# A change to a kernel

A Trainium2 kernel in raw Bass. Each change is traced through the code before it is run; then its result is given, and at the end why.

## The inputs

From the reference program:

~~~python
kernel_name = 'mk_seq_preln_d2_jaxref_r8_5cf0f2'
~~~

The reference program's inputs, by name, type and shape:

~~~text
L0_attn_x: float32 [1, 2048, 128]
L0_attn_w_qkv: float32 [384, 128]
L0_attn_w_out: float32 [128, 128]
L0_attn_gamma: float32 [128]
L0_attn_beta: float32 [128]
L0_ffn_W_r: float32 [128, 128]
L0_ffn_W_k: float32 [128, 128]
L0_ffn_W_v: float32 [128, 128]
L0_ffn_mu_r: float32 [128]
L0_ffn_mu_k: float32 [128]
L1_attn_Wq: float32 [128, 128]
L1_attn_Wk: float32 [128, 128]
L1_attn_Wv: float32 [128, 128]
L1_attn_Wp: float32 [128, 128]
L1_attn_bp: float32 [128]
L1_ffn_router_w: float32 [16, 128]
L1_ffn_correction_bias: float32 [16]
L1_ffn_gate_w: float32 [16, 128, 32]
L1_ffn_up_w: float32 [16, 128, 32]
L1_ffn_down_w: float32 [16, 32, 128]
L1_ffn_shared_gate_w: float32 [256, 128]
L1_ffn_shared_up_w: float32 [256, 128]
L1_ffn_shared_down_w: float32 [128, 256]
~~~

## The kernel

This version passes the check below. Parts that the changes do not touch are left out, as marked.

~~~python
from contextlib import ExitStack
import concourse.bass as bass
import numpy as np
from concourse import mybir
F32 = mybir.dt.float32
BF16 = mybir.dt.bfloat16
U32 = mybir.dt.uint32
ALU = mybir.AluOpType
ACT = mybir.ActivationFunctionType
AX = mybir.AxisListType
P = 128
T, C = 2048, 128
NT = T // P
H, HD = 16, 8
PAD = 16
CHUNK = 512
NC = T // CHUNK
TPC = CHUNK // P
EPS = 1e-5
HIGH, MID, LOW = range(3)
PAIRS = [(HIGH, HIGH), (HIGH, MID), (HIGH, LOW), (MID, HIGH), (MID, MID), (LOW, HIGH)]
RUNS = [[(0, 3, HIGH, 0), (3, 2, MID, 0), (5, 1, LOW, 0)], [(0, 3, HIGH, 1), (3, 2, HIGH, 1), (5, 1, HIGH, 0)]]
ROW_BIAS = HD * len(PAIRS)
ROW_MAX = ROW_BIAS + 3
ROW_PAD = ROW_MAX + 3
KR = 96
WK = PAD + T + PAD
HALF = 16
QB = P - 2 * HALF
NB = -(-T // QB)
G = 4
HG = H // G
VC = HD + 1
SECOND_HALF = (PAD + T // 2 - P) // QB + 1
ADD_LAG, STAT_LAG, NORM_LAG, TURN_LAG, KEEP_LAG = 3, 6, 7, 10, 9
FIRST_UNIT = list(range(0, 32, 2)) + list(range(1, 32, 2))
MASKED = -1e30
A_BANKS = (0, 1, 7)
LAST_BANKS = (4, 5, 0, 1)
E, TOPK, EG, TOPG, HE, HS = 16, 4, 4, 2, 32, 256
MT_R = E * HE // P
MT_S = HS // P
MT = MT_R + MT_S
EARLY = 14
MT_ORDER = list(range(MT_R, MT)) + list(range(MT_R))
class Count:
    def __init__(self, eng, sem, base=0):
        self.eng, self.sem, self.n = eng, sem, base
    def up(self, ins):
        ins.then_inc(self.sem, 1)
        self.n = self.n + 1
    def settle(self):
        self.eng.wait_ge(self.sem, self.n)
def build(nc, a, out):
    ctx = ExitStack()
    with ctx:
        def sb(name, shape, dt=F32):
            return ctx.enter_context(nc.sbuf_tensor(name, shape, dt))
        def sem(name):
            return ctx.enter_context(nc.semaphore(name))
        QA = sb("QA", [P, H, T], BF16)
        KA = sb("KA", [P, H, WK], BF16)
        X = sb("X", [P, NT, C])
        big = sb("big", [P, G * T])
        OT = big[:, :].rearrange("p (g n) -> p g n", g=G)
        q_parts = big[:, 0:3 * T // 2].bitcast(BF16).rearrange("p (i n) -> p i n", i=3)
        k_parts = big[:, 3 * T // 2:3 * (T + WK) // 2].bitcast(BF16).rearrange("p (i n) -> p i n", i=3)
        V = sb("V", [P, NB, H, VC])
        V1 = V[:, 0:NT, :, :]
        ring = sb("ring", [P, 8 * CHUNK + 64])
        PR = ring[:, 0:8 * CHUNK].rearrange("p (b n) -> p b n", b=8)
        XT = ring[:, 0:WK]
        xhat = ring[:, WK:WK + 2 * CHUNK].rearrange("p (b t c) -> p b t c", b=2, t=TPC)
        resid = ring[:, WK + 2 * CHUNK:WK + 4 * CHUNK].rearrange("p (b n) -> p b n", b=2)
        masked = ring[0:QB, 4 * CHUNK:8 * CHUNK].rearrange("p (b h n) -> p b h n", b=G, h=HG)
        vflat = V[:, :, :, :].rearrange("p a b c -> p (a b c)")
        mix = vflat[:, 0:6 * CHUNK].rearrange("p (b n) -> p b n", b=6)
        On = vflat[:, 0:2 * C].rearrange("p (b c) -> p b c", b=2)
        OnT = vflat[:, 2 * C:4 * C].rearrange("p (b c) -> p b c", b=2)
        wqkv = [sb("wqkv0", [P, 3 * C]), sb("wqkv1", [P, 3 * C])]
        wo = [sb("wo0", [P, C]), sb("wo1", [P, C])]
        wmix = sb("wmix", [P, 3, C])
        vecs = sb("vecs", [P, 6])
        GAMMA, BETA, MU_R, MU_K, OM_R, OM_K = (vecs[:, i:i + 1] for i in range(6))
        ident = sb("ident", [P, P])
        identb = sb("identb", [P, P], BF16)
        maskA = sb("maskA", [QB, P])
        maskB = sb("maskB", [P, HG, QB], BF16)
        bp = sb("bp", [P, C])
        half = sb("half", [P, TPC])
        stats = sb("stats", [P, TPC, 6])
        mv = sb("mv", [P, NT, 2])
        rs = sb("rs", [P, NT])
        rs1 = sb("rs1", [P, NT])
        tmp4 = sb("tmp4", [P, 3, NT])
        shift = rs1
        rawmax = sb("rawmax", [P, 2, 32])
        block_max = rawmax[0:QB, :, :].rearrange("p a b -> p (a b)")[:, 0:3 * H].rearrange("p (b h) -> p b h", b=3)
        rowmax = sb("rowmax", [P, 16])
        negres = sb("negres", [P, 16])
        mparts = sb("mparts", [P, P], BF16)
        zero16 = sb("zero16", [P, 16])
        minus_max = sb("minus_max", [P, 16])
        mrow = sb("mrow", [48, P], BF16)
        rz = sb("rz", [P, 2, H])
        qaf = QA[:, :, :].rearrange("p h n -> p (h n)").bitcast(F32)
        gate = qaf[:, 0:512]
        upw = qaf[:, 512:1024]
        down = qaf[:, 1024:1536].rearrange("p (m c) -> p m c", m=MT_R)
        sgate = qaf[:, 1536:1792]
        sup = qaf[:, 1792:2048]
        sdown = qaf[:, 2048:2304].rearrange("p (m c) -> p m c", m=MT_S)
        router = qaf[:, 2304:2320]
        cbias = qaf[:, 2320:2336]
        spread = qaf[:, 2336:2336 + 256].bitcast(BF16).rearrange("p (m n) -> p m n", m=MT_R)
        combT = qaf[:, 2600:2600 + T // 2].bitcast(BF16)
        silu = qaf[:, 3700:3700 + 2 * CHUNK].rearrange("p (b n) -> p b n", b=2)
        hid = qaf[:, 4800:4800 + 3 * MT * CHUNK].rearrange("p (b m n) -> p b m n", b=3, m=MT)
        kaf = KA[:, :, :].rearrange("p h n -> p (h n)").bitcast(F32)
        rt = kaf[:, 0:16 * NT * E].rearrange("p (b t e) -> p b t e", b=16, t=NT)
        pre = kaf[:, 10 * NT * E:16 * NT * E].rearrange("p (b t e) -> p b t e", b=3, t=NT)
        combp = kaf[:, 16 * NT * E:16 * NT * E + NT * 24].bitcast(BF16).rearrange("p (t i) -> p t i", t=NT)
        ps = ctx.enter_context(nc.psum_tensor("ps", [P, 8, CHUNK], F32))
        q_kept = nc.dram_tensor("q_kept", [3, HD, H, T], BF16).ap()
        k_kept = nc.dram_tensor("k_kept", [3, HD, H, WK], BF16).ap()
        x_d = a["x"].rearrange("(c t p) n -> c p t n", c=NC, p=P)
        out_d = out.rearrange("(c t p) n -> c p t n", c=NC, p=P)
        x_in = [sem(f"x_in{c}") for c in range(NC)]
        w_in = sem("w_in")
        w2_in = sem("w2_in")
        bp_added = sem("bp_added")
        ones_ready = sem("ones_ready")
        om_ready = sem("om_ready")
        x_ready = [None] + [sem(f"x_ready{n}") for n in (1, 2, 3)]
        stats_ready = [sem(f"stats_ready{n}") for n in range(4)]
        rstd_ready = [sem(f"rstd_ready{n}") for n in range(4)]
        xhat_ready = [sem(f"xhat_ready{n}") for n in range(4)]
        turned = [sem(f"turned{n}") for n in range(4)]
        xt_ready = [sem(f"xt_ready{n}") for n in range(4)]
        dve = sem("dve")
        pool = sem("pool")
        resid_in_x = sem("resid_in_x")
        L = range(2)
        qk_made = [sem(f"qk_made{n}") for n in L]
        high_ready = [sem(f"high_ready{n}") for n in L]
        resid_ready = [sem(f"resid_ready{n}") for n in L]
        mid_ready = [sem(f"mid_ready{n}") for n in L]
        low_ready = [sem(f"low_ready{n}") for n in L]
        v_made = [sem(f"v_made{n}") for n in L]
        v_ready = [sem(f"v_ready{n}") for n in L]
        parts_kept = [sem(f"parts_kept{n}") for n in L]
        rows_in = [sem(f"rows_in{n}") for n in L]
        first_in = sem("first_in")
        qk_in = [[sem(f"qk_in{n}_{g}") for g in range(G)] for n in L]
        zeroed = [sem(f"zeroed{n}") for n in L]
        a_made = [sem(f"a_made{n}") for n in L]
        a_read = [sem(f"a_read{n}") for n in L]
        mparts_ready = [sem(f"mparts_ready{n}") for n in L]
        mid_max = [sem(f"mid_max{n}") for n in L]
        rowmax_ready = sem("rowmax_ready")
        mt_made = [sem(f"mt_made{n}") for n in L]
        mrow_ready = [sem(f"mrow_ready{n}") for n in L]
        mrow_in = [sem(f"mrow_in{n}") for n in L]
        b_made = [sem(f"b_made{n}") for n in L]
        exp_done = [sem(f"exp_done{n}") for n in L]
        pv_done = [sem(f"pv_done{n}") for n in L]
        o_kept = [sem(f"o_kept{n}") for n in L]
        o_turned = [sem(f"o_turned{n}") for n in L]
        on_ready = [sem(f"on_ready{n}") for n in L]
        on_turned = [sem(f"on_turned{n}") for n in L]
        ont_ready = [sem(f"ont_ready{n}") for n in L]
        proj_made = [sem(f"proj_made{n}") for n in L]
        mixed = sem("mixed")
        rk_made = sem("rk_made")
        sig_ready = sem("sig_ready")
        relu_ready = sem("relu_ready")
        kact_ready = sem("kact_ready")
        vm_made = sem("vm_made")
        logits_made = sem("logits_made")
        scores_ready = sem("scores_ready")
        comb_ready = sem("comb_ready")
        comb_turned = sem("comb_turned")
        combT_ready = sem("combT_ready")
        g_made = sem("g_made")
        u_made = sem("u_made")
        silu_ready = sem("silu_ready")
        gu_ready = sem("gu_ready")
        cb_made = sem("cb_made")
        hid_ready = sem("hid_ready")
        down_made = sem("down_made")
        y_ready = sem("y_ready")
        stored = sem("stored")
        block = ctx.enter_context(nc.Block())
        def part(s, i, c):
            first = c * CHUNK + s * PAD
            return (q_parts, k_parts)[s][:, i, first:first + CHUNK]
        @block.sync
        def _(sp):
            def weight(dst, src, s=w_in):
                sp.dma_start(dst, src).then_inc(s, 16)
            sp.dma_start(X[:, 0:TPC, :], x_d[0]).then_inc(x_in[0], 16)
            weight(ident[:, :], a["ident"])
            weight(vecs[:, 0:4], a["vecs"])
            weight(wqkv[0][:, :], a["wqkv0"])
            for c in range(1, NC):
                sp.dma_start(X[:, c * TPC:(c + 1) * TPC, :], x_d[c]).then_inc(x_in[c], 16)
            weight(identb[:, :], a["identb"], w2_in)
            weight(maskA[:, :], a["maskA"], w2_in)
            weight(maskB[:, :, :], a["maskB"], w2_in)
            weight(wo[0][:, :], a["wo0"], w2_in)
            weight(wmix[:, :, :], a["wmix"], w2_in)
            weight(wqkv[1][:, :], a["wqkv1"], w2_in)
            weight(wo[1][:, :], a["wo1"], w2_in)
            weight(bp[:, :], a["bp_rows"], w2_in)
            def operands(n):
                if n == 1:
                    sp.wait_ge(b_made[0], NB * HG)
                    sp.wait_ge(mrow_in[0], 48 * NB)
                if n == 0:
                    sp.dma_start(QA[ROW_BIAS:ROW_BIAS + 3, :, :], a["ones"][:, :, 0:T]).then_inc(rows_in[n], 16)
                    sp.dma_start(QA[ROW_MAX:KR, :, :], a["zeros"][:, :, 0:T]).then_inc(rows_in[n], 16)
                    sp.dma_start(KA[ROW_PAD:KR, :, :], a["zeros"][0:KR - ROW_PAD]).then_inc(rows_in[n], 16)
                    sp.dma_start(KA[ROW_MAX:ROW_MAX + 3, :, :], a["ones"]).then_inc(rows_in[n], 16)
                else:
                    sp.dma_start(QA[ROW_MAX:ROW_MAX + 3, :, :], a["zeros"][0:3, :, 0:T]).then_inc(rows_in[n], 16)
                sp.dma_start(KA[ROW_BIAS:ROW_BIAS + 3, :, :], a[f"kbias{n}"]).then_inc(rows_in[n], 16)
                for c in range(NC):
                    for s in range(2):
                        sp.wait_ge(high_ready[n], 2 * c + s + 1)
                        sp.wait_ge(low_ready[n], 2 * c + s + 1)
                        first = c * CHUNK + (PAD if s and (c or n) else 0)
                        end = (c + 1) * CHUNK + (PAD if s else 0) + (PAD if s and c == NC - 1 and n == 0 else 0)
                        if n == 0 and c == 0 and s == 1:
                            sp.wait_ge(zeroed[0], 1)
                        kept, source = ((q_kept, q_parts), (k_kept, k_parts))[s]
                        sp.dma_start(kept[:, :, :, first:end].rearrange("i d h n -> (d h) i n"), source[:, :, first:end])\
                          .then_inc(parts_kept[n], 16)
                    if c == NC // 2 - 1:
                        sp.wait_ge(parts_kept[n], 16 * NC)
                        for i in range(len(PAIRS)):
                            load_pair(i, 0, slice(0, H if n == 0 else HG), qk_in[0][0] if n == 0 else first_in)
                if n == 0:
                    return
                sp.wait_ge(parts_kept[n], 2 * NC * 16)
# ... lines 245 to 259 left out
            def load_pair(i, half_, heads, loaded):
                q_cols = slice(half_ * T // 2, (half_ + 1) * T // 2)
                k_cols = (slice(0, PAD + T // 2), slice(PAD + T // 2, WK))[half_]
                rows = slice(HD * i, HD * (i + 1))
                sp.dma_start(QA[rows, heads, q_cols], q_kept[PAIRS[i][0], :, heads, q_cols]).then_inc(loaded, 16)
                sp.dma_start(KA[rows, heads, k_cols], k_kept[PAIRS[i][1], :, heads, k_cols]).then_inc(loaded, 16)
# ... lines 266 to 292 left out
        def _(pe):
            def turn_xhat(n, c, banks):
                pe.wait_ge(xhat_ready[n], c + 1)
                if c >= 2:
                    pe.wait_ge(xt_ready[n], c - 1)
                for i in range(TPC):
                    mm = pe.transpose(ps[:, banks[c % 2], i * P:(i + 1) * P], xhat[:, c % 2, i, :], ident[:, :])
                mm.then_inc(turned[n], 1)
            def qk(n, c):
                pe.wait_ge(xt_ready[2 * n], c + 1)
                for s in range(2):
                    if c >= 1:
                        pe.wait_ge(resid_ready[n], 2 * (c - 1) + s + 1)
                        pe.wait_ge(high_ready[n], 2 * (c - 1) + s + 1)
                    pe.matmul(ps[:, 2 + s, :], wqkv[n][:, s * C:(s + 1) * C],
                              XT[:, PAD + c * CHUNK:PAD + (c + 1) * CHUNK], start=True, stop=True).then_inc(qk_made[n], 1)
            def values(n, blocks):
                for b in blocks:
                    k = b // 4
                    if b % 4 == 0 and k >= 2:
                        pe.wait_ge(v_ready[n], k - 1)
                    first = b * QB if n == 0 else PAD + b * P
                    nk = min(P, WK - first)
                    mm = pe.matmul(ps[0:nk, 4 + k % 2, (b % 4) * P:(b % 4 + 1) * P], XT[:, first:first + nk],
                                   wqkv[n][:, 2 * C:3 * C], start=True, stop=True)
                    if b % 4 == 3 or b == (NB if n == 0 else NT) - 1:
                        mm.then_inc(v_made[n], 1)
# ... lines 320 to 381 left out
            def sums(t, g):
                nq, k = min(QB, T - t * QB), HG * t + g
                nk = min(P, WK - t * QB)
                pe.wait_ge(exp_done[0], k + 1)
                if g == 0 and t >= 2:
                    pe.wait_ge(o_kept[0], t - 1)
                for hh in range(HG):
                    mm = pe.matmul(ps[32 * hh:32 * hh + VC, 4 + t % 2, g * QB:g * QB + nq], V[0:nk, t, g * HG + hh, :],
                                   PR[0:nk, g, hh * QB:hh * QB + nq], start=True, stop=True, skip_group_check=True)
                mm.then_inc(pv_done[0], 1)
            LEAD = 4
            for i in range(NB + LEAD + 1):
                for g in range(G):
                    if i < NB:
                        a_scores(i, g)
                    if g == 3 and 1 <= i <= NB:
                        pe.wait_ge(mparts_ready[0], i)
                        if i >= 2:
                            pe.wait_ge(mrow_ready[0], i - 1)
                        pe.transpose(ps[:, 6, :].bitcast(BF16)[0:48, 0:QB], mparts[0:QB, 0:48],
                                     identb[0:QB, 0:QB]).then_inc(mt_made[0], 1)
                    if LEAD <= i < NB + LEAD:
                        b_scores(i - LEAD, g)
                    k = HG * (i - LEAD) + g - 1
                    if 0 <= k < HG * NB:
                        sums(k // HG, k % HG)
            pe.wait_ge(o_kept[0], NB)
            def receptance_keys(c):
                pe.wait_ge(mixed, 2 * c + 1)
                if c == 0:
                    pe.wait_ge(x_ready[1], NT)
                else:
                    pe.wait_ge(sig_ready, c)
                for i in range(TPC):
                    mm = pe.matmul(ps[:, 0, i * P:(i + 1) * P], mix[:, 0, i * P:(i + 1) * P], wmix[:, 0, :],
                                   start=True, stop=True)
                mm.then_inc(rk_made, 1)
                pe.wait_ge(mixed, 2 * c + 2)
                if c >= 1:
                    pe.wait_ge(relu_ready, c)
                pe.matmul(ps[:, 1, :], wmix[:, 1, :], mix[:, 1, :], start=True, stop=True).then_inc(rk_made, 1)
            for j in range(NT + TURN_LAG - TPC):
                project(0, j)
                if j >= TURN_LAG and (j - TURN_LAG) % TPC == 0:
                    turn_xhat(1, (j - TURN_LAG) // TPC, (6, 7))
            receptance_keys(0)
            turn_xhat(1, NC - 1, (6, 7))
            for c in range(NC + 2):
                if c < NC:
                    pe.wait_ge(kact_ready, c + 1)
                    if c >= 1:
                        pe.wait_ge(x_ready[2], c)
                    for i in range(TPC):
                        mm = pe.matmul(ps[:, 4, i * P:(i + 1) * P], mix[:, 3, i * P:(i + 1) * P], wmix[:, 2, :],
                                       start=True, stop=True)
                    mm.then_inc(vm_made, 1)
                if c + 1 < NC:
                    receptance_keys(c + 1)
                if 1 <= c <= NC:
                    turn_xhat(2, c - 1, (6, 7))
                if c >= 2:
                    qk(1, c - 2)
            pe.wait_ge(x_ready[2], NC)
            pe.wait_ge(low_ready[1], 2 * NC)
            def a_tile(u, g, k, hh, qt, half_, q0):
                n = u * 32 + k
                if not isinstance(n, int) or n >= 2:
                    pe.wait_ge(a_read[1], n - 1)
                h = g * HG + hh
                for i in range(2):
                    k0 = PAD + half_ * 1024 + i * CHUNK
                    mm = pe.matmul(ps[:, 2 * (k % 2) + i, :], QA[0:KR, h, bass.ds(q0 + qt * P, P)],
                                   KA[0:KR, h, k0:k0 + CHUNK], start=True, stop=True)
                mm.then_inc(a_made[1], 1)
            def b_tile(u, g, kt, hh, q0, last):
                n = (u * NT + kt) * HG + hh
                if last and hh >= 2 and kt == 0:
                    pe.wait_ge(a_read[1], NC * G * 32)
                elif last and kt >= 1:
                    pe.wait_ge(exp_done[1], n - 3)
                elif not isinstance(n, int) or n >= 2:
                    pe.wait_ge(exp_done[1], n - 1)
                h = g * HG + hh
                bank = LAST_BANKS[hh] if last else 4 + hh % 2
                pe.matmul(ps[:, bank, :], KA[0:KR, h, PAD + kt * P:PAD + (kt + 1) * P],
                          QA[0:KR, h, bass.ds(q0, CHUNK)], start=True, stop=True).then_inc(b_made[1], 1)
            def sum_tile(u, g, kt):
                pe.wait_ge(exp_done[1], (u * NT + kt + 1) * HG)
                if kt == 0:
                    pe.wait_ge(o_kept[1], u + 1)
                for hh in range(HG):
                    mm = pe.matmul(ps[32 * hh:32 * hh + VC, 6, :], V1[:, kt, g * HG + hh, :],
                                   PR[:, (kt % 2) * HG + hh, :], start=(kt == 0), stop=(kt == NT - 1),
                                   skip_group_check=True)
                mm.then_inc(pv_done[1], 1)
            def turn_maxima(u):
                pe.wait_ge(mparts_ready[1], u + 1)
                if not isinstance(u, int) or u >= 1:
                    pe.wait_ge(mrow_ready[1], u)
                pe.transpose(ps[:, 7, :].bitcast(BF16)[:, 0:P], mparts[:, :], identb[:, :]).then_inc(mt_made[1], 1)
            A_ALL = [(hh, qt, hf) for hh in range(HG) for qt in range(4) for hf in range(2)]
            AHEAD, TURN_AT = 8, 13
            def unit(qc, g, blocks, final=False):
                u = qc * G + g
                q0 = qc * CHUNK
                def a_next(k):
                    s = AHEAD + k
                    g2 = g + 1 + s // 32
                    over = g2 >= G
                    if final and over:
                        return
                    a_tile(u + 1 + s // 32, g2 % G, s % 32, *A_ALL[s % 32], q0 + (CHUNK if over else 0))
                for kt in blocks:
                    if kt == 0:
                        pe.wait_ge(mrow_in[1], 16 * HG * (u + 1))
                    last = final and g == G - 1
                    b_tile(u, g, kt, 0, q0, last)
                    b_tile(u, g, kt, 1, q0, last)
                    a_next(2 * kt)
                    a_next(2 * kt + 1)
                    b_tile(u, g, kt, 2, q0, last)
                    b_tile(u, g, kt, 3, q0, last)
                    if kt >= 1:
                        sum_tile(u, g, kt - 1)
                    elif not isinstance(u, int) or u >= 1:
                        sum_tile(u - 1, (g - 1) % G, NT - 1)
                    if kt == TURN_AT and not (final and g == G - 1):
                        turn_maxima(u + 1)
            pe.wait_ge(rows_in[1], 32)
            pe.wait_ge(first_in, 16 * 2 * len(PAIRS))
            for k, tile in enumerate(FIRST_UNIT):
                if k == 16:
                    pe.wait_ge(qk_in[1][0], 16 * 2 * len(PAIRS))
                a_tile(0, 0, k, *A_ALL[tile], 0)
                if k < NT:
                    values(1, [k])
            pe.wait_ge(v_ready[1], NT // 4)
            pe.wait_ge(xt_ready[2], NC)
            pe.wait_ge(ones_ready, 1)
            pe.wait_ge(qk_in[1][1], 16 * 6)
            for s in range(AHEAD):
                if s == 4:
                    turn_maxima(0)
                a_tile(1, 1, s, *A_ALL[s], 0)
            for g in range(2, G):
                pe.wait_ge(qk_in[1][g], 16 * 6)
            unit(0, 0, range(1))
            with pe.Fori(0, NC - 1) as qc:
                unit(qc, 0, range(1, NT))
                for g in range(1, G):
                    unit(qc, g, range(NT))
                unit(qc + 1, 0, range(1), False)
            unit(NC - 1, 0, range(1, NT), True)
            for g in range(1, G):
                unit(NC - 1, g, range(NT), True)
            sum_tile(NC * G - 1, G - 1, NT - 1)
            def gate_up(c, i):
                k, m = c * MT + i, MT_ORDER[i]
                cols = XT[:, PAD + c * CHUNK:PAD + (c + 1) * CHUNK]
                wg = gate[:, m * P:(m + 1) * P] if m < MT_R else sgate[:, (m - MT_R) * P:(m - MT_R + 1) * P]
                wu = upw[:, m * P:(m + 1) * P] if m < MT_R else sup[:, (m - MT_R) * P:(m - MT_R + 1) * P]
                if k >= 2:
                    pe.wait_ge(silu_ready, k - 1)
                pe.matmul(ps[:, k % 2, :], wg, cols, start=True, stop=True).then_inc(g_made, 1)
                if k >= 2:
                    pe.wait_ge(gu_ready, k - 1)
                pe.matmul(ps[:, 2 + k % 2, :], wu, cols, start=True, stop=True).then_inc(u_made, 1)
            def comb_rows(c, m):
                k = c * MT_R + m
                if k >= 2:
                    pe.wait_ge(hid_ready, k - 1)
                pe.matmul(ps[:, 4 + 2 * (k % 2), :], spread[:, m, :], combT[:, c * CHUNK:(c + 1) * CHUNK],
                          start=True, stop=True).then_inc(cb_made, 1)
            def down_proj(c):
                pe.wait_ge(hid_ready, (c + 1) * MT_R)
                if c >= 2:
                    pe.wait_ge(y_ready, c - 1)
                for i in range(TPC):
                    for m in range(MT):
                        wd = down[:, m, :] if m < MT_R else sdown[:, m - MT_R, :]
                        mm = pe.matmul(ps[:, 5 + 2 * (c % 2), i * P:(i + 1) * P], hid[:, c % 3, m, i * P:(i + 1) * P],
                                       wd, start=(m == 0), stop=(m == MT - 1))
                    if i == TPC - 1:
                        mm.then_inc(down_made, 1)
                    if c + 1 < NC:
                        comb_rows(c + 1, i)
            def logits(tiles):
                for j in tiles:
                    mm = pe.matmul(ps[:, 5, j * E:(j + 1) * E], XT[:, PAD + j * P:PAD + (j + 1) * P], router,
                                   start=True, stop=True)
                mm.then_inc(logits_made, 1)
            pe.wait_ge(o_kept[1], NC * G + 1)
            for j in range(NT + TURN_LAG - TPC):
                project(1, j)
                if j >= TURN_LAG and (j - TURN_LAG) % TPC == 0:
                    turn_xhat(3, (j - TURN_LAG) // TPC, (6, 7))
            pe.wait_ge(w_in, 16 * 12)
            pe.wait_ge(x_ready[3], NT)
            pe.wait_ge(xt_ready[3], NC - 1)
            logits(range(NT - TPC))
            gate_up(0, 0)
            gate_up(0, 1)
            turn_xhat(3, NC - 1, (6, 7))
            pe.wait_ge(xt_ready[3], NC)
            logits(range(NT - TPC, NT))
            for k in range(2, EARLY):
                gate_up(k // MT, k % MT)
            pe.wait_ge(comb_ready, 1)
            for j in range(NT):
                bank = ps[:, 6 + j // 8, :].bitcast(BF16)
                mm = pe.transpose(bank[0:48, j % 8 * P:(j % 8 + 1) * P], combp[:, j, :], identb[:, :])
            mm.then_inc(comb_turned, 1)
            pe.wait_ge(combT_ready, 2)
            for m in range(MT_R):
                comb_rows(0, m)
                k = EARLY + m
                gate_up(k // MT, k % MT)
            for c in range(NC):
                down_proj(c)
                if c == 0:
                    for i in range(MT):
                        gate_up(3, i)
        @block.scalar
        def _(act):
            def keep_xt(n, c, banks):
                act.wait_ge(turned[n], c + 1)
                dst = XT[:, PAD + c * CHUNK:PAD + (c + 1) * CHUNK]
                src = ps[:, banks[c % 2], :]
                if n == 0:
                    act.activation(dst, src, ACT.Identity, bias=BETA, scale=GAMMA).then_inc(xt_ready[n], 1)
                else:
                    act.activation(dst, src, ACT.Copy).then_inc(xt_ready[n], 1)
            def normalise(n, c):
                act.wait_ge(rstd_ready[n], c + 1)
                if c >= 2:
                    act.wait_ge(turned[n], c - 1)
                for i in range(TPC):
                    t = c * TPC + i
                    ins = act.activation(xhat[:, c % 2, i, :], X[:, t, :], ACT.Identity, bias=shift[:, t:t + 1],
                                         scale=rs[:, t:t + 1])
                ins.then_inc(xhat_ready[n], 1)
            def high_part(n, c, s):
                act.wait_ge(qk_made[n], 2 * c + s + 1)
                act.activation(part(s, HIGH, c), ps[:, 2 + s, :], ACT.Copy)\
                   .then_inc(high_ready[n], 1)
            def mid_part(n, c, s):
                act.wait_ge(resid_ready[n], 2 * c + s + 1)
                act.activation(part(s, MID, c), resid[:, s, :], ACT.Copy)\
                   .then_inc(mid_ready[n], 1)
            def split_parts(n, c):
                high_part(n, c, 0)
                high_part(n, c, 1)
                mid_part(n, c, 0)
                mid_part(n, c, 1)
            def keep_values(n, k):
                blocks = NB if n == 0 else NT
                act.wait_ge(v_made[n], k + 1)
                n4 = min(4, blocks - 4 * k)
                for b in range(4 * k, 4 * k + n4):
                    nk = min(P, WK - b * QB) if n == 0 else P
                    ins = act.activation(V[0:nk, b, :, 0:HD],
                                         ps[0:nk, 4 + k % 2, b % 4 * P:(b % 4 + 1) * P].rearrange("p (h d) -> p h d", h=H),
                                         ACT.Copy)
                ins.then_inc(v_ready[n], 1)
            act.wait_ge(w_in, 16 * 3)
            keep_xt(0, 0, (0, 1))
            keep_xt(0, 1, (0, 1))
            for c in range(NC):
                high_part(0, c, 0)
                high_part(0, c, 1)
                if c + 2 < NC:
                    keep_xt(0, c + 2, (0, 1))
                mid_part(0, c, 0)
                mid_part(0, c, 1)
            for k in range(-(-NB // 4)):
                keep_values(0, k)
            act.wait_ge(v_made[0], -(-NB // 4))
            act.wait_ge(low_ready[0], 2 * NC)
            act.wait_ge(parts_kept[0], 2 * NC * 16)
            def exps(t, g):
                act.wait_ge(b_made[0], t * HG + g + 1)
                if not isinstance(t, int) or t >= 1:
                    act.wait_ge(pv_done[0], t * HG + g - HG + 1)
                act.activation(PR[:, g, 0:HG * QB], ps[:, 2 + g % 2, 0:HG * QB], ACT.Exp, scale=HD ** -0.5)\
                   .then_inc(exp_done[0], 1)
            def keep_sums(t, par, nq=QB):
                act.wait_ge(pv_done[0], (t + 1) * HG)
                act.activation(OT[:, :, bass.ds(t * QB, nq)],
                               ps[:, 4 + par, 0:G * QB].rearrange("p (g n) -> p g n", g=G)[:, :, 0:nq],
                               ACT.Copy).then_inc(o_kept[0], 1)
            for g in range(G):
                exps(0, g)
            with act.Fori(1, NB - 1, 2) as t:
                for d in range(2):
                    exps(t + d, 0)
                    exps(t + d, 1)
                    keep_sums(t + (d - 1), d)
                    exps(t + d, 2)
                    exps(t + d, 3)
            exps(NB - 1, 0)
            exps(NB - 1, 1)
            keep_sums(NB - 2, NB % 2)
            exps(NB - 1, 2)
            exps(NB - 1, 3)
            keep_sums(NB - 1, (NB - 1) % 2, T - (NB - 1) * QB)
            def turn_back(n, j):
                act.wait_ge(on_turned[n], j + 1)
                if j >= 2:
                    act.wait_ge(proj_made[n], j - 1)
                act.activation(OnT[:, j % 2, :], ps[:, 2 + j % 2, 0:P], ACT.Copy).then_inc(ont_ready[n], 1)
            def gates(c):
                act.wait_ge(rk_made, 2 * c + 1)
                if c >= 1:
                    act.wait_ge(x_ready[2], c)
                act.activation(mix[:, 4, :], ps[:, 0, :], ACT.Sigmoid).then_inc(sig_ready, 1)
                act.wait_ge(rk_made, 2 * c + 2)
                if c >= 1:
                    act.wait_ge(kact_ready, c)
                act.activation(mix[:, 2, :], ps[:, 1, :], ACT.Relu).then_inc(relu_ready, 1)
            for j in range(NT + KEEP_LAG - TPC):
                if j < NT:
                    turn_back(0, j)
                if j >= NORM_LAG and (j - NORM_LAG) % TPC == 0 and j - NORM_LAG < NT:
                    normalise(1, (j - NORM_LAG) // TPC)
                if j >= KEEP_LAG and (j - KEEP_LAG) % TPC == 0:
                    keep_xt(1, (j - KEEP_LAG) // TPC, (6, 7))
            gates(0)
            keep_xt(1, NC - 1, (6, 7))
            for c in range(NC + 2):
                if 1 <= c < NC:
                    gates(c)
                if 1 <= c <= NC:
                    normalise(2, c - 1)
                    act.wait_ge(mixed, 2 * min(c + 1, NC))
                    keep_xt(2, c - 1, (6, 7))
                if c >= 2:
                    split_parts(1, c - 2)
            act.wait_ge(x_ready[2], NC)
            for k in range(NT // 4):
                keep_values(1, k)
            act.wait_ge(v_made[1], NT // 4)
            act.wait_ge(low_ready[1], 2 * NC)
            act.wait_ge(parts_kept[1], 2 * NC * 16)
            def exp_round(r, first=False, last=False):
                for b in range(8):
                    act.wait_ge(b_made[1], r * 8 + b + 1)
                    if b % 4 == 0 and not first:
                        act.wait_ge(pv_done[1], r * 2 + b // 4 - 1)
                    bank = LAST_BANKS[b % HG] if last else 4 + b % 2
                    act.activation(PR[:, b, :], ps[:, bank, :], ACT.Exp, scale=HD ** 0.5)\
                       .then_inc(exp_done[1], 1)
            exp_round(0, first=True)
            with act.Fori(1, (NC * G - 1) * NT // 2) as r:
                exp_round(r)
            with act.Fori((NC * G - 1) * NT // 2, NC * G * NT // 2) as r:
                exp_round(r, last=True)
            for j in range(NT + KEEP_LAG - TPC + 1):
                if j < NT:
                    turn_back(1, j)
                if j >= NORM_LAG and (j - NORM_LAG) % TPC == 0 and j - NORM_LAG < NT:
                    normalise(3, (j - NORM_LAG) // TPC)
                if j >= KEEP_LAG and (j - KEEP_LAG) % TPC == 0:
                    keep_xt(3, (j - KEEP_LAG) // TPC, (6, 7))
            act.wait_ge(logits_made, 2)
            act.activation(rt[:, 0, :, :], ps[:, 5, 0:NT * E].rearrange("p (t e) -> p t e", t=NT), ACT.Sigmoid)\
               .then_inc(scores_ready, 1)
            for k in range(NC * MT):
                act.wait_ge(g_made, k + 1)
                if k >= 2:
                    act.wait_ge(gu_ready, k - 1)
                act.activation(silu[:, k % 2, :], ps[:, k % 2, :], ACT.Silu).then_inc(silu_ready, 1)
                if k == EARLY - 1:
                    act.wait_ge(comb_turned, 1)
                    act.wait_ge(zeroed[1], 1)
                    for i in range(2):
                        act.activation(combT[0:48, i * 1024:(i + 1) * 1024], ps[0:48, 6 + i, :].bitcast(BF16),
                                       ACT.Copy).then_inc(combT_ready, 1)
        @block.vector
        def _(v):
            chain = Count(v, dve)
            def stat(n, c):
                t0 = c * TPC
                for i in range(TPC):
                    if n in (1, 3):
                        v.wait_ge(x_ready[n], t0 + i + 1)
                    chain.up(v.bn_stats(stats[:, i, :], X[:, t0 + i, :]))
                chain.settle()
                for i in range(TPC):
                    ins = v.bn_aggr(mv[:, t0 + i, :], stats[:, i, :])
                    if i < TPC - 1:
                        chain.up(ins)
                ins.then_inc(stats_ready[n], 1)
                v.wait_ge(stats_ready[n], c + 1)
                chain.settle()
            def normalise(n, c):
                v.wait_ge(rstd_ready[n], c + 1)
                if c >= 2:
                    v.wait_ge(turned[n], c - 1)
                for i in range(TPC):
                    t = c * TPC + i
                    ins = v.tensor_scalar(xhat[:, c % 2, i, :], X[:, t, :], mv[:, t, 0:1], rs[:, t:t + 1],
                                          ALU.subtract, ALU.mult)
                    if i < TPC - 1:
                        chain.up(ins)
                ins.then_inc(xhat_ready[n], 1)
            def left_by_high(n, c):
                for s in range(2):
                    k = 2 * c + s
                    v.wait_ge(high_ready[n], k + 1)
                    if c >= 1:
                        v.wait_ge(low_ready[n], k - 1)
                    v.tensor_tensor(resid[:, s, :], ps[:, 2 + s, :], part(s, HIGH, c), ALU.subtract).then_inc(resid_ready[n], 1)
            def left_by_mid(n, c):
                for s in range(2):
                    v.wait_ge(mid_ready[n], 2 * c + s + 1)
                    v.tensor_tensor(part(s, LOW, c), resid[:, s, :], part(s, MID, c), ALU.subtract)\
                     .then_inc(low_ready[n], 1)
# ... lines 799 to 804 left out
            def norm_and_stream(c):
                normalise(0, c)
                v.wait_ge(xhat_ready[0], c + 1)
                chain.settle()
                for i in range(TPC):
                    t = c * TPC + i
                    ins = v.tensor_scalar(X[:, t, :], X[:, t, :], tmp4[:, 1, t:t + 1], tmp4[:, 2, t:t + 1],
                                          ALU.mult, ALU.add)
                    if i < TPC - 1:
                        chain.up(ins)
                ins.then_inc(resid_in_x, 1)
# ... lines 816 to 824 left out
            def maxima(t, t3, copy=True):
                for g in range(G):
                    bank = ps[0:QB, A_BANKS[(t3 * G + g) % 3], :]
                    v.wait_ge(a_made[0], t * G + g + 1)
                    for hh in range(HG):
                        h = g * HG + hh
                        ins = v.tensor_tensor_reduce(masked[:, g, hh, :], bank[:, hh * P:(hh + 1) * P], maskA[:, :],
                                                     1.0, -3e38, ALU.add, ALU.max, block_max[:, t3, h:h + 1])
                    ins.then_inc(a_read[0], 1)
                    if g == 3 and copy:
                        keep_row(t - 1)
            def keep_row(t):
                v.wait_ge(mt_made[0], t + 1)
                if not isinstance(t, int) or t >= 1:
                    v.wait_ge(mrow_in[0], t * 48)
                v.tensor_copy(mrow[:, 0:QB], ps[:, 6, :].bitcast(BF16)[0:48, 0:QB]).then_inc(mrow_ready[0], 1)
# ... lines 841 to 844 left out
            def inverse_sums(n, j):
                v.wait_ge(o_turned[n], j + 1)
                bank = ps[:, j % 2, :].rearrange("p (h n) -> p h n", h=H)
                chain.up(v.reciprocal(rz[:, j % 2, :], bank[:, :, HD]))
            def normed(n, j):
                bank = ps[:, j % 2, :].rearrange("p (h n) -> p h n", h=H)
                chain.settle()
                if j >= 2:
                    v.wait_ge(on_turned[n], j - 1)
                v.tensor_tensor(On[:, j % 2, :].rearrange("p (h d) -> p h d", h=H), bank[:, :, 0:HD],
                                rz[:, j % 2, :].unsqueeze(2).to_broadcast([P, H, HD]), ALU.mult).then_inc(on_ready[n], 1)
            def add_proj(n, j):
                v.wait_ge(proj_made[n], j + 1)
                v.tensor_tensor(X[:, j, :], ps[:, 4 + j % 2, 0:P], X[:, j, :], ALU.add).then_inc(x_ready[2 * n + 1], 1)
# ... lines 859 to 869 left out
            def mix_tokens(c):
                x0 = PAD + c * CHUNK
                cur, prev = XT[:, x0:x0 + CHUNK], XT[:, x0 - 1:x0 - 1 + CHUNK]
                v.wait_ge(xt_ready[1], c + 1)
                for s, (mu, om) in enumerate(((MU_R, OM_R), (MU_K, OM_K))):
                    if c >= 1:
                        v.wait_ge(rk_made, 2 * c - 1 + s)
                    chain.up(v.tensor_scalar(mix[:, 5, :], prev, om, None, ALU.mult))
                    chain.settle()
                    v.scalar_tensor_tensor(out=mix[:, s, :], in0=cur, scalar=mu, in1=mix[:, 5, :],
                                           op0=ALU.mult, op1=ALU.add).then_inc(mixed, 1)
                    v.wait_ge(mixed, 2 * c + s + 1)
            def gate_values(c):
                v.wait_ge(sig_ready, c + 1)
                v.wait_ge(vm_made, c + 1)
                chain.up(v.tensor_tensor(mix[:, 5, :], ps[:, 4, :], mix[:, 4, :], ALU.mult))
                chain.settle()
                xc = X[:, c * TPC:(c + 1) * TPC, :].rearrange("p t c -> p (t c)")
                v.tensor_tensor(xc, mix[:, 5, :], xc, ALU.add).then_inc(x_ready[2], 1)
                v.wait_ge(x_ready[2], c + 1)
# ... lines 890 to 908 left out
            def reduce_tiles(u, par, tiles):
                for k in tiles:
                    v.wait_ge(a_made[1], u * 32 + k + 1)
                    v.tensor_reduce(rawmax[:, par, k:k + 1], ps[:, 2 * (k % 2):2 * (k % 2) + 2, :], AX.XY, ALU.max)\
                     .then_inc(a_read[1], 1)
            def unit_maxima(u, par):
                v.wait_ge(a_read[1], u * 32 + 32)
                halves = rawmax[:, par, :].rearrange("p (a b) -> p a b", b=2)
                v.tensor_reduce(rowmax[:, :], halves, AX.X, ALU.max).then_inc(rowmax_ready, 1)
            def keep_rows(u):
                v.wait_ge(mt_made[1], u + 1)
                if not isinstance(u, int) or u >= 1:
                    v.wait_ge(mrow_in[1], 16 * HG * u)
                v.tensor_copy(mrow[:, :], ps[:, 7, :].bitcast(BF16)[0:48, 0:P]).then_inc(mrow_ready[1], 1)
            def keep_unit(u, g, q0):
                v.wait_ge(pv_done[1], u * NT + NT)
                v.tensor_copy(OT[:, g, bass.ds(q0, CHUNK)], ps[:, 6, :]).then_inc(o_kept[1], 1)
            def reduce_unit(u, g, more=8):
                reduce_tiles(u + 1, (g + 1) % 2, range(10, 32))
                unit_maxima(u + 1, (g + 1) % 2)
                reduce_tiles(u + 2, g % 2, range(0, min(4, more)))
                keep_rows(u + 1)
                reduce_tiles(u + 2, g % 2, range(min(4, more), more))
# ... lines 932 to 966 left out
            S, SB, TOP, CMP, MASK, SEL, W, TMP = (rt[:, i] for i in range(8))
            TOP8 = TOP[:, :, 0:8]
            gv = lambda x: x.rearrange("p t (g e) -> p (t g) e", g=EG)
            GS = rt[:, 8].rearrange("p t e -> p (t e)")
            def do(ins):
                chain.up(ins)
                chain.settle()
            def small(i):
                return GS[:, 64 * i:64 * (i + 1)]
# ... lines 976 to 990 left out
            def hidden_units():
                k = hidden.n
                c, m = k // MT, MT_ORDER[k % MT]
                v.wait_ge(silu_ready, k + 1)
                v.wait_ge(u_made, k + 1)
                if c >= 3 and k % MT == 0:
                    v.wait_ge(down_made, c - 2)
                hidden.up(v.tensor_tensor(hid[:, c % 3, m, :], ps[:, 2 + k % 2, :], silu[:, k % 2, :], ALU.mult))
            def add_experts(c):
                v.wait_ge(down_made, c + 1)
                xc = X[:, c * TPC:(c + 1) * TPC, :].rearrange("p t c -> p (t c)")
                v.tensor_tensor(xc, ps[:, 5 + 2 * (c % 2), :], xc, ALU.add).then_inc(y_ready, 1)
            def wins(score, n, won, cmp):
                do(v.memset(won, 0.0))
                for d in range(1, n):
                    c = cmp[:, :, 0:n - d]
                    do(v.tensor_tensor(c, score[:, :, 0:n - d], score[:, :, d:n], ALU.is_ge))
                    chain.up(v.tensor_tensor(won[:, :, 0:n - d], won[:, :, 0:n - d], c, ALU.add))
                    chain.settle()
                    chain.up(v.scalar_tensor_tensor(out=won[:, :, d:n], in0=won[:, :, d:n], scalar=1.0, in1=c,
                                                    op0=ALU.add, op1=ALU.subtract))
                    hidden_units()
                    chain.settle()
# ... lines 1014 to 1057 left out
            def weight_units(c, beside=0):
                for i in range(MT_R):
                    v.wait_ge(cb_made, c * MT_R + i + 1)
                    v.wait_ge(gu_ready, c * MT + MT_S + i + 1)
                    h = hid[:, c % 3, i, :]
                    v.tensor_tensor(h, ps[:, 4 + 2 * (i % 2), :], h, ALU.mult).then_inc(hid_ready, 1)
                    if i < beside:
                        hidden_units()
            while hidden.n < EARLY:
                hidden_units()
            weight_units(0, MT_R)
# ... lines 1069 to 1078 left out
            def do(ins):
                chain.up(ins)
                chain.settle()
# ... lines 1082 to 1154 left out
def parts_of(x):
    bf = mybir.dt.np(BF16)
    left, got = np.asarray(x, np.float64), []
    for _ in range(3):
        p = left.astype(np.float32).astype(bf)
        got.append(p)
        left = left - p.astype(np.float64)
    return np.stack(got)
# ... lines 1163 to 1188 left out
def kernel(**inputs):
# ... lines 1190 to 1214 left out
    for name, v in arrays.items():
        v = _np.ascontiguousarray(v)
        given[f"in_{name}"] = v
        aps[name] = nc.dram_tensor(f"in_{name}", v.shape, _mybir.dt.from_np(v.dtype), kind="ExternalInput").ap()
    out = nc.dram_tensor("out", (T, C), _mybir.dt.from_np(_np.dtype("float32")), kind="ExternalOutput").ap()
# ... lines 1220 to 1223 left out
~~~

## The check

Each version is built for the chip and then run in the instruction-level simulator with its race detector on. The run must end, and the outputs must be finite and agree with the reference within bounds. A version can fail by a data race, a semaphore race, a deadlock, NaN or inf, wrong values, a read of memory that it has not written, or a refusal by the build. The simulator fills memory that was never written with NaN and refuses most reads of bytes that still belong to an earlier tile.

## Change 1, to the kernel above

~~~diff
--- before.py
+++ after.py
@@ -41,7 +41,7 @@
 MT_R = E * HE // P
 MT_S = HS // P
 MT = MT_R + MT_S
-EARLY = 14
+EARLY = 13
 MT_ORDER = list(range(MT_R, MT)) + list(range(MT_R))
 class Count:
     def __init__(self, eng, sem, base=0):
@@ -579,12 +579,10 @@
             pe.wait_ge(x_ready[3], NT)
             pe.wait_ge(xt_ready[3], NC - 1)
             logits(range(NT - TPC))
-            gate_up(0, 0)
-            gate_up(0, 1)
             turn_xhat(3, NC - 1, (6, 7))
             pe.wait_ge(xt_ready[3], NC)
             logits(range(NT - TPC, NT))
-            for k in range(2, EARLY):
+            for k in range(EARLY):
                 gate_up(k // MT, k % MT)
             pe.wait_ge(comb_ready, 1)
             for j in range(NT):
~~~

### Trace

1. The diff, hunk by hunk.
 - Hunk 1 sets `EARLY` from 14 to 13. Printed users are the PE early loop, `k = EARLY + m`, the ACT test `if k == EARLY - 1` and the vector loop `while hidden.n < EARLY`.
 - Hunk 2 drops `gate_up(0, 0)` and `gate_up(0, 1)` from before `turn_xhat(3, NC - 1, (6, 7))` and starts the later loop at 0. It touches PSUM banks 0 to 3, `g_made`, `u_made`, `silu_ready` and `gu_ready`.

2. Hunk 2 first: does any instruction between the old and new place need those two matmul pairs? In between stand `turn_xhat(3, 3)`, which waits on `xhat_ready[3]` >= 4 and `xt_ready[3]` >= 2, then the wait for `xt_ready[3]` >= 4 and the last `logits`. ACT makes `xt_ready[3]` in its projection loop, before its first `g_made` wait. ACT then waits for `logits_made` >= 2 before `scores_ready`, again ahead of `g_made`. Nothing there depends on `gate_up`. The turn uses bank 7, logits bank 5, gate and up banks 0 to 3, so the move itself closes as sound.

3. Constants for hunk 1: `MT_R` = 16*32/128 = 4, `MT_S` = 256/128 = 2, `MT` = 6, `NC` = 4. ACT runs `for k in range(NC * MT)`, which is 24 trips, and trip k has `act.wait_ge(g_made, k + 1)`. The last trip requires 24.

4. PE calls of `gate_up`, counted by hand:
 - `for k in range(EARLY)` gives k = 0 to 12, 13 calls.
 - The loop over `range(MT_R)` gives k = 13, 14, 15, 16, four calls.
 - `for i in range(MT): gate_up(3, i)` gives k = 18 to 23, six calls.
 The sum is 23, and k = 17 is never issued. With `EARLY` = 14 the middle loop gave 14 to 17 and the sum was 24. Each call increments `g_made` and `u_made` once, so both stop at 23.

5. Is another incrementer of `g_made` possible? It is only raised by TensorE inside `gate_up`, whose calls are all printed in the PE tail. The left-out PE parts hold `a_scores`, `b_scores` and `project`, which come before this tail.

6. Early trips under the new value. ACT's copy to `combT` now follows k = 12; it waits on `comb_turned` >= 1, which PE reaches after 13 gate matmuls and `comb_ready`. ACT k = 12 needs `g_made` >= 13, which is met. `combT_ready` reaches 2 and `comb_rows(0, 0)` can go. The DVE instructions that raise `comb_ready` are left out; whether more than 13 hidden units precede it cannot be read, and if so the stop would merely come sooner.

7. Does a race or a bank conflict arise at the gap before the end? PE k = 18 waits on `silu_ready` >= 17 and writes bank 0; ACT trip 16, the last reader of bank 0, is done. Its up matmul waits on `gu_ready` >= 17 and writes bank 2. ACT trip 17 waits on `g_made` >= 18, now met by k = 18, and reads bank 1, which still holds k = 15. PE k = 19 waits on `silu_ready` >= 18 before it writes bank 1, so that read is ordered. DVE unit 17 likewise reads bank 3 with k = 15's product, and PE k = 19 waits on `gu_ready` >= 18 before writing it. The Trainium skill page on PSUM makes two engines in one bank and quadrant the hazard; here waits keep them apart. The stale data are finite and written, so `hid[:, 2, 3, :]` gets a wrong value, but no output comparison happens until the run ends.

8. Last trips. PE k = 23 waits on `silu_ready` >= 22; ACT trip 21 needs `g_made` >= 22, given by the call k = 22. After k = 23 the count is 23, so ACT trip 22 passes. ACT trip 23 waits on `g_made` >= 24, which nothing can supply. `silu_ready` stays at no more than 23.

9. Consequence downstream: DVE's unit k = 23 needs `silu_ready` >= 24 and `u_made` >= 24. `weight_units(3)` at i = 3 needs `gu_ready` >= 3*6 + 2 + 3 + 1 = 24. `hid_ready` then cannot reach 16, and `down_proj(3)` waits on it for ever. The vector lines 1069 to 1078 are left out, but no arrangement there raises `g_made`.

10. Weighing: the moved calls are harmless. The missing k = 17 leaves stale values for one hidden tile, but the stuck ACT wait on `g_made` >= 24 is certain on every schedule and prevents the run from ending. A hang is the forecast.

Verdict before the run: it deadlocks (chance of passing: 2 in 100).

### Result

The version deadlocked.

~~~text
DeadlockException: Deadlock detected!
simulate(): machine quiescent with 8 timeline(s) still parked — deadlock:
  The program has branches, so an instruction said to be still to come may never run.
  Core 0: DVE is stuck at I-9599 (TensorTensor, kernel.py:1061): gu_ready (Sem211) is 23 and must be >= 24. Everything found on this core that adds to it has run; DVE I-9573 (TensorTensor, kernel.py:996) is the last in program order.
  Core 0: ACT is stuck at I-7323 (EventSemaphore, just before kernel.py:750): g_made (Sem208) is 23 and must be >= 24. Everything found on this core that adds to it has run; PE I-6598 (Matmult, kernel.py:545) is the last in program order.
  Core 0: PE is stuck at I-6669 (EventSemaphore, just before kernel.py:562): hid_ready (Sem213) is 15 and must be >= 16. DVE I-9599 (TensorTensor, kernel.py:1061) would add 1, but DVE is stuck at it.
  Core 0: PL is stuck at I-9929 (EventSemaphore, just after kernel.py:1087): barrier_Pool_Activation_PE_DVE_SP_gather (Sem96) is 0 and must be >= 4. ACT I-9920 (Drain, just after kernel.py:750) would add 1, but comes 3 instructions after I-7323, where ACT is stuck; 3 more instructions would add to it.
  Core 0: SP is stuck at I-433 (DMACopy, kernel.py:290): y_ready (Sem215) is 2 and must be >= 3. DVE I-9601 (TensorTensor, kernel.py:1000) would add 1, but comes 1 instruction after I-9599, where DVE is stuck; 1 more instruction would add to it.
~~~

## Trying a fix

Step 4 found the missing `gate_up` 17: ACT's `g_made` stays at 23, needing 24. DVE's `gu_ready` also ends at 23 with every adder run, so DVE lacks a `hidden_units` call too. Both engines must reach 18 units before their unchanged remainders, keeping `EARLY` at 13.

~~~diff
--- before.py
+++ after.py
@@ -595,4 +595,6 @@
                 k = EARLY + m
                 gate_up(k // MT, k % MT)
+            for k in range(EARLY + MT_R, (NC - 1) * MT):
+                gate_up(k // MT, k % MT)
             for c in range(NC):
                 down_proj(c)
@@ -1065,4 +1067,6 @@
                 hidden_units()
             weight_units(0, MT_R)
+            while hidden.n < (NC - 1) * MT:
+                hidden_units()
             for c in range(NC):
                 if c + 1 < NC:
~~~

PE issues k = 17 before `down_proj(0)`; its waits for 16 on `silu_ready` and `gu_ready` are met by ACT trip 15 and DVE unit 15. DVE then runs unit 17, and both remainders start from 18 as in the passing version, ending at 24. The risk is the left-out vector lines 1069 to 1078: they likely add six units, since the failing count was 13 + 4 + 6 = 23. That agreement outweighs the risk. Chance of passing: 94 in 100.

The patched version passed the check.

The run confirms that both engines now reach 24 with `EARLY` at 13; the patched version was not run on a chip. The patch cures the fault and keeps both hunks of the change. On PE and DVE it gives up only placing unit 17 among the first 18 without a further loop. That lines 1069 to 1078 add six units was inferred from the failing total, not read. Hunk 1 was not tested alone.

## Why change 1 failed

The deciding rule comes from the code: the increments of a semaphore must add up to at least the highest count waited for. Before the change, `EARLY` + `MT_R` = 14 + 4 = 18 met the fixed start 3*6 of `gate_up(3, i)`, so no unit was skipped. A chip would hang too (not run): the Trainium skill's page on debugging hangs names unsatisfiable semaphore waits as a cause.

The trace in hindsight. The forecast of a hang was right, and step 4 decided it, with the 24 ACT trips of steps 3 and 8.

Step 9 is false in "DVE's unit k = 23 needs `silu_ready` >= 24": no such unit is issued. Every adder to `gu_ready` had run and left 23, so the units end at k = 22 and DVE is short by itself. The same step's wait of 24 in `weight_units(3)` and `hid_ready` short of 16 are right.

Step 6 left open, over left-out lines, an earlier stop at `comb_ready`; the result settles that none occurred. The stale k = 17 data of step 7 is absent from the patched version, which issues k = 17.

To carry over. When a constant that splits a series of calls between loops changes, recount on every engine the calls in all parts, including a later part with fixed indices such as `gate_up(3, i)`, and compare each total with the highest value waited for.
